# Reordering the prologue: weight scaling and U turns start first, and image 0's V turns move into the U loop, across the DMA, ScalarE, VectorE and TensorE streams

A Trainium2 kernel in raw Bass, reviewed for correctness before it was run.

## The reference

~~~python
import numpy as np
import jax
import jax.numpy as jnp
def _softmax(x, axis=-1):
    return jax.nn.softmax(x, axis=axis)
def _gelu(x):
    return jax.nn.gelu(x, approximate=True)
def _silu(x):
    return jax.nn.silu(x)
def _sigmoid(x):
    return jax.nn.sigmoid(x)
def _layernorm(x, axis=-1, eps=1e-5):
    m = jnp.mean(x, axis=axis, keepdims=True)
    v = jnp.var(x, axis=axis, keepdims=True)
    return (x - m) / jnp.sqrt(v + eps)
def _scatter_add(tgt, idx, src, axis=0):
    return tgt.at[idx].add(src)
def _segment_sum(src, seg, n):
    return jax.ops.segment_sum(src, seg, n)
kernel_name = 'mk_metaformer_d1_conv_nchw256_713bdd'
def setup_inputs(seed: int = 0):
    np.random.seed(seed)
    _w = jnp.asarray
    def _rec_inputs():
        import jax
        import jax.numpy as jnp
        _gk = jax.random.key(seed)
        x = -0.0006537 + 1.001 * jax.random.normal(jax.random.fold_in(_gk, 1), (4, 256, 48, 48), jnp.float32)
        return x
    x = _rec_inputs()
    def _L0_conv_setup():
        import jax, jax.numpy as jnp
        import numpy as np
        from jax import lax
        BN_EPS = 1e-05
        DIL = 2
        PAD = 6
        K = 7
        def _attn_kernel(x, w1, b1, w2, b2, bn_gamma, bn_beta, bn_mean, bn_var):
            k = lax.conv_general_dilated(x, w1, window_strides=(1, 1), padding=[(PAD, PAD), (PAD, PAD)], rhs_dilation=(DIL, DIL), dimension_numbers=('NCHW', 'OIHW', 'NCHW'))
            k = jax.nn.relu(k + b1[None, :, None, None])
            k = lax.conv_general_dilated(k, w2, window_strides=(1, 1), padding='VALID', dimension_numbers=('NCHW', 'OIHW', 'NCHW')) + b2[None, :, None, None]
            inv = bn_gamma * lax.rsqrt(bn_var + BN_EPS)
            k = k * inv[None, :, None, None] + (bn_beta - bn_mean * inv)[None, :, None, None]
            k = jax.nn.relu(k)
            return jax.nn.softmax(k, axis=1)
        key = jax.random.key(seed)
        ks = jax.random.split(key, 8)
        B, C, H, W = (4, 256, 48, 48)
        x = jax.random.normal(ks[0], (B, C, H, W), dtype=jnp.float32)
        w1 = jax.random.normal(ks[1], (128, C, 7, 7), dtype=jnp.float32) * 0.02
        b1 = jax.random.normal(ks[2], (128,), dtype=jnp.float32) * 0.02
        w2 = jax.random.normal(ks[3], (49, 128, 1, 1), dtype=jnp.float32) * 0.05
        b2 = jax.random.normal(ks[4], (49,), dtype=jnp.float32) * 0.02
        bn_gamma = jnp.ones((49,), dtype=jnp.float32)
        bn_beta = jnp.zeros((49,), dtype=jnp.float32)
        bn_mean = jnp.zeros((49,), dtype=jnp.float32)
        bn_var = jnp.ones((49,), dtype=jnp.float32)
        return {'x': x, 'w1': w1, 'b1': b1, 'w2': w2, 'b2': b2, 'bn_gamma': bn_gamma, 'bn_beta': bn_beta, 'bn_mean': bn_mean, 'bn_var': bn_var}
    _L0_conv_all = _L0_conv_setup()
    _L0_conv_in = {k: v for k, v in _L0_conv_all.items() if k in ('w1', 'b1', 'w2', 'b2', 'bn_gamma', 'bn_beta', 'bn_mean', 'bn_var', )}
    del _L0_conv_all
    def _L0_ffn_setup():
        import math
        import jax, jax.numpy as jnp
        import numpy as np
        CAPACITY_FACTOR = 1.25
        TOP_K = 2
        LN_EPS = 1e-05
        def _layer_norm(x, gamma, beta):
            mu = jnp.mean(x, axis=-1, keepdims=True)
            var = jnp.var(x, axis=-1, keepdims=True)
            return (x - mu) * jax.lax.rsqrt(var + LN_EPS) * gamma + beta
        key = jax.random.key(seed)
        ks = jax.random.split(key, 4)
        B, S, D, F, E = (8, 4096, 256, 512, 8)
        x = jax.random.normal(ks[0], (B, S, D), dtype=jnp.float32)
        Wr = jax.random.normal(ks[1], (D, E), dtype=jnp.float32) / np.sqrt(D)
        br = jnp.zeros((E,), jnp.float32)
        W1 = jax.random.normal(ks[2], (E, D, F), dtype=jnp.float32) / np.sqrt(D)
        b1 = jnp.zeros((E, F), jnp.float32)
        W2 = jax.random.normal(ks[3], (E, F, D), dtype=jnp.float32) / np.sqrt(F)
        b2 = jnp.zeros((E, D), jnp.float32)
        gamma = jnp.ones((D,), jnp.float32)
        beta = jnp.zeros((D,), jnp.float32)
        return {'x': x, 'Wr': Wr, 'br': br, 'W1': W1, 'b1': b1, 'W2': W2, 'b2': b2, 'gamma': gamma, 'beta': beta}
    _L0_ffn_all = _L0_ffn_setup()
    _L0_ffn_in = {k: v for k, v in _L0_ffn_all.items() if k in ('Wr', 'br', 'W1', 'b1', 'W2', 'b2', 'gamma', 'beta', )}
    del _L0_ffn_all
    return {
        "x": x,
        "L0_conv_w1": _L0_conv_in["w1"],
        "L0_conv_b1": _L0_conv_in["b1"],
        "L0_conv_w2": _L0_conv_in["w2"],
        "L0_conv_b2": _L0_conv_in["b2"],
        "L0_conv_bn_gamma": _L0_conv_in["bn_gamma"],
        "L0_conv_bn_beta": _L0_conv_in["bn_beta"],
        "L0_conv_bn_mean": _L0_conv_in["bn_mean"],
        "L0_conv_bn_var": _L0_conv_in["bn_var"],
        "L0_ffn_Wr": _L0_ffn_in["Wr"],
        "L0_ffn_br": _L0_ffn_in["br"],
        "L0_ffn_W1": _L0_ffn_in["W1"],
        "L0_ffn_b1": _L0_ffn_in["b1"],
        "L0_ffn_W2": _L0_ffn_in["W2"],
        "L0_ffn_b2": _L0_ffn_in["b2"],
        "L0_ffn_gamma": _L0_ffn_in["gamma"],
        "L0_ffn_beta": _L0_ffn_in["beta"],
    }
def reference(x, L0_conv_w1, L0_conv_b1, L0_conv_w2, L0_conv_b2, L0_conv_bn_gamma, L0_conv_bn_beta, L0_conv_bn_mean, L0_conv_bn_var, L0_ffn_Wr, L0_ffn_br, L0_ffn_W1, L0_ffn_b1, L0_ffn_W2, L0_ffn_b2, L0_ffn_gamma, L0_ffn_beta):
    import jax
    import jax.numpy as jnp
    def _L0_conv_ref(x, w1, b1, w2, b2, bn_gamma, bn_beta, bn_mean, bn_var):
        import jax, jax.numpy as jnp
        import numpy as np
        from jax import lax
        BN_EPS = 1e-05
        DIL = 2
        PAD = 6
        K = 7
        def _attn_kernel(x, w1, b1, w2, b2, bn_gamma, bn_beta, bn_mean, bn_var):
            k = lax.conv_general_dilated(x, w1, window_strides=(1, 1), padding=[(PAD, PAD), (PAD, PAD)], rhs_dilation=(DIL, DIL), dimension_numbers=('NCHW', 'OIHW', 'NCHW'))
            k = jax.nn.relu(k + b1[None, :, None, None])
            k = lax.conv_general_dilated(k, w2, window_strides=(1, 1), padding='VALID', dimension_numbers=('NCHW', 'OIHW', 'NCHW')) + b2[None, :, None, None]
            inv = bn_gamma * lax.rsqrt(bn_var + BN_EPS)
            k = k * inv[None, :, None, None] + (bn_beta - bn_mean * inv)[None, :, None, None]
            k = jax.nn.relu(k)
            return jax.nn.softmax(k, axis=1)
        B, C, H, W = x.shape
        attn = _attn_kernel(x, w1, b1, w2, b2, bn_gamma, bn_beta, bn_mean, bn_var)
        xp = jnp.pad(x, ((0, 0), (0, 0), (PAD, PAD), (PAD, PAD)))
        out = jnp.zeros_like(x)
        for p in range(K * K):
            ki, kj = divmod(p, K)
            oi, oj = (ki * DIL, kj * DIL)
            patch = xp[:, :, oi:oi + H, oj:oj + W]
            out = out + patch * attn[:, p][:, None, :, :]
        return out
    def _L0_ffn_ref(x, Wr, br, W1, b1, W2, b2, gamma, beta):
        import math
        import jax, jax.numpy as jnp
        import numpy as np
        CAPACITY_FACTOR = 1.25
        TOP_K = 2
        LN_EPS = 1e-05
        def _layer_norm(x, gamma, beta):
            mu = jnp.mean(x, axis=-1, keepdims=True)
            var = jnp.var(x, axis=-1, keepdims=True)
            return (x - mu) * jax.lax.rsqrt(var + LN_EPS) * gamma + beta
        B, S, D = x.shape
        E = Wr.shape[1]
        N = B * S
        K = TOP_K
        logits = jnp.mean(x, axis=1) @ Wr + br
        routing_weights = jax.nn.softmax(logits, axis=-1)
        capacity = float(math.ceil(N * CAPACITY_FACTOR / E))
        expected_loads = routing_weights.sum(axis=0) * (N / B)
        scale = jnp.where(expected_loads > capacity, capacity / expected_loads, 1.0)
        routing_weights = jax.nn.softmax(routing_weights * scale, axis=-1)
        rw_tok = jnp.broadcast_to(routing_weights[:, None, :], (B, S, E)).reshape(N, E)
        top_w, top_i = jax.lax.top_k(rw_tok, K)
        top_w = jax.nn.softmax(top_w, axis=-1)
        xf = x.reshape(N, D)
        h = jax.nn.gelu(jnp.einsum('nd,edf->enf', xf, W1) + b1[:, None, :], approximate=False)
        y = jnp.einsum('enf,efd->end', h, W2) + b2[:, None, :]
        w_dense = jnp.zeros((N, E), x.dtype).at[jnp.arange(N)[:, None], top_i].add(top_w)
        out = jnp.einsum('ne,end->nd', w_dense, y).reshape(B, S, D)
        out = _layer_norm(out + x, gamma, beta)
        return out
    def _gn(v, G=32, eps=1e-5):
        B_, C_, H_, W_ = v.shape
        g = v.reshape(B_, G, C_ // G, H_, W_)
        m = jnp.mean(g, axis=(2, 3, 4), keepdims=True)
        s = jnp.var(g, axis=(2, 3, 4), keepdims=True)
        return ((g - m) / jnp.sqrt(s + eps)).reshape(v.shape)
    def _ln_c(v, eps=1e-6):
        m = jnp.mean(v, axis=1, keepdims=True)
        s = jnp.var(v, axis=1, keepdims=True)
        return (v - m) / jnp.sqrt(s + eps)
    def _ln_t(v, eps=1e-5):
        m = jnp.mean(v, axis=-1, keepdims=True)
        s = jnp.var(v, axis=-1, keepdims=True)
        return (v - m) / jnp.sqrt(s + eps)
    def _to_tokens(v):
        B_, C_, H_, W_ = v.shape
        return v.reshape(B_, C_, H_ * W_).transpose(0, 2, 1)
    def _from_tokens(t, like):
        B_, C_, H_, W_ = like.shape
        return t.transpose(0, 2, 1).reshape(B_, C_, H_, W_)
    x = x + _L0_conv_ref(_ln_c(x), L0_conv_w1, L0_conv_b1, L0_conv_w2, L0_conv_b2, L0_conv_bn_gamma, L0_conv_bn_beta, L0_conv_bn_mean, L0_conv_bn_var)
    t = _to_tokens(x)
    t = t + _L0_ffn_ref(_ln_t(t), L0_ffn_Wr, L0_ffn_br, L0_ffn_W1, L0_ffn_b1, L0_ffn_W2, L0_ffn_b2, L0_ffn_gamma, L0_ffn_beta)
    x = _from_tokens(t, x)
    return x
_drawn_inputs = setup_inputs
def setup_inputs(seed=0):
    import zlib
    import numpy as np
    out = dict(_drawn_inputs(seed))
    spreads = {'L0_conv_bn_gamma': (1.0, 0.2),
     'L0_conv_bn_beta': (0.0, 0.564),
     'L0_conv_bn_mean': (0.0, 0.768),
     'L0_conv_bn_var': (1.0, 0.6),
     'L0_ffn_br': (0.0, 0.1),
     'L0_ffn_b1': (0.0, 0.377),
     'L0_ffn_b2': (0.0, 0.1),
     'L0_ffn_gamma': (1.0, 0.2),
     'L0_ffn_beta': (0.0, 0.1)}
    factors = {'L0_conv_b1': 23.538, 'L0_conv_b2': 8.0, 'L0_ffn_Wr': 8.0}
    for name, (base, spread) in spreads.items():
        noise = np.random.default_rng([zlib.crc32(name.encode()), seed]).standard_normal(out[name].shape)
        drawn = base * np.exp(spread * noise) if base else spread * noise
        out[name] = jnp.asarray(drawn.astype(out[name].dtype))
    for name, factor in factors.items():
        out[name] = (out[name] * factor).astype(out[name].dtype)
    return out
~~~

## The kernel before

This version passed the check below.

Parts that the change does not touch are left out, as marked.

~~~python
from contextlib import ExitStack
import concourse.bass as bass
from concourse import mybir
from concourse.bass import ds
ALU = mybir.AluOpType
ACT = mybir.ActivationFunctionType
F32 = mybir.dt.float32
F32R = mybir.dt.float32r
F16 = mybir.dt.float16
BF16 = mybir.dt.bfloat16
U32 = mybir.dt.uint32
AX = mybir.AxisListType
P = 128
B, C, HH, WW = 4, 256, 48, 48
KS = 7
ROWS = [3, 0, 1, 2, 4, 5, 6]
TAPS = KS * KS
SIDE = HH // 2
IMGS = B * 4
PIX = SIDE * SIDE
N = IMGS * PIX
SB = N // B
CC = C // P
CMID = 128
TR = 4
TT = TR * SIDE
NT = SIDE // TR
BI = IMGS // B
MO = 6
TILES = SIDE // MO
POINTS = [p for a in (1.0, 0.625, 1.5, 0.375, 3.0) for p in (a, -a)] + [0.0]
NP = len(POINTS) + 1
PAIRS = (NP - 2) // 2
ROWT = SIDE * TILES
BW = BI * ROWT
VCOLS = NP * TR * TILES
V_TURNS = CC * NT // 2
OG = 16
W_IN_V = 5
DATA_BITS, TAP_BITS = 11, 14
ATT_SCALE = 1024.0
EPAD = 66
LN_STEPS = 2 * NT + 2
LN_SLOT = {0: 1, 3: 2, 6: 3, 9: 4}
SPLIT_SLOT = {2: 1, 5: 2, 8: 3, 11: 4}
Y_STEPS = 2 + 8 * (PAIRS - 1) + 2
SHIFTED, NORMED, SM_STEPS = (3, 6, 16, 26), (13, 23, 33, 40), 40
SM_EACH = 10
CENTRE = TAPS // 2
BN_STEPS = 6
THIRDS = (0, 64, 96)
SIG_STEPS = 7
EXPERTS = 8
B2_UNITS = 2
UNITS_1, UNITS = EXPERTS + 1, 2 * EXPERTS + 1 + B2_UNITS
STAGES, UNITS_SLOT = 3, {2: 2, 3: 3, 4: 3, 5: 3, 6: 4, 7: 2, 8: 2}
SUMS_AT = 448
# ... lines 58 to 121 left out
BROWS = 5
TB = BROWS * SIDE
NB = -(-SIDE // BROWS)
TL = PIX - (NB - 1) * TB
BLK = 3
R = KS // 2
EDGE = [w for w in range(SIDE) if w < R or w >= SIDE - R]
HHS = [(d, h) for d in (-1, 0, 1) for h in range(BROWS) if h - R < BROWS * (d + 1) and h + R >= BROWS * d]
XB = 4
SBANKS, OBANKS = 3, 3
EARLY = IMGS - BI
GROUPS = ((0, EARLY, 8), (EARLY, BI, SIDE))
EARLY_SLOTS = {(7, 0): 4, (7, 1): 4, (8, 0): 4, (8, 1): 4, (9, 0): 3, (9, 1): 3, (10, 0): 3, (10, 1): 3, (11, 0): 3, (11, 1): 2}
LATE_SLOTS = {8: 2, 9: 3, 10: 3, 11: 3}
TURN_AT = {2: 0, 4: 1, 5: 2, 6: 3}
STATS_AT = {8: 0, 11: 1, 14: 2}
SHIFTS = 64
T_SUMS = (NB + 1) // 2
T_STEPS = 2 * NB + 2
TSB = 4
ADDED = 1
def window(d, h, w):
    return TB * d - SIDE * (h - R) - (w - R)
G0 = -min(window(d, h, SIDE - 1) for d, h in HHS)
GW = G0 + max(window(d, h, 0) for d, h in HHS) + P
LO = 64
MAP = NB * TB
FILED = IMGS - 2 * BI
def spread_table():
    import numpy as np
    g = np.zeros((P, len(EDGE) + 1, GW), np.float16)
    for v, w in enumerate([SIDE // 2] + EDGE):
        for ki in range(KS):
            for kj in range(KS):
                if 0 <= w + kj - R < SIDE:
                    g[[ki * KS + kj, LO + ki * KS + kj], v, SIDE * ki + kj + G0] = 1
    return g
def mix_phase(nc, xt, w1g, b1, w2, b2, bn_gamma, bn_beta, bn_mean, bn_var, ident_d, spread_d, data_d, tap_d, xs_d, attn_d, ln_d, t_d, stat_d,
              mean, ident, const_loads, experts, largest, wsum):
    PIECES = CC * KS
    OGS = CMID // OG
    PAIRS_OG = OGS // 2
    U_TURNS = PAIRS_OG * PIECES // 2
    U_PAIR = PIECES // 2
    MAGS_FIRST, MAGS_THEN = (1, 4), (1, 3)
    LN_PARTS, NORM_PARTS = {1: 0, 2: 1, 3: 2}, {0: 0, 2: 1, 4: 2}
    XHI_AT, SPREAD_AT, BN_AT, LN_BACK_AT = 5, 4, 2, 5
    XBUFS = 3
    POOL_SET = 3
    BACK = [float(v) for v in toom_tables()[2]]
    with ExitStack() as ctx:
        def sb(name, shape, dt):
            return ctx.enter_context(nc.sbuf_tensor(name, shape, dt))
        def ps(name, shape):
            return ctx.enter_context(nc.psum_tensor(name, shape, F32))
        def sem(name):
            return ctx.enter_context(nc.semaphore(name))
        U = sb("U", [P, NP, 2, PIECES, CMID], F16)
        V = sb("V", [P, 2, 2, NP, CC, BI, ROWT], F16)
        xall = sb("xa", [P, XBUFS, NT, C], F32)
        xa = xall[0:TT]
        work = sb("work", [P, 12 * BW + 2 * MAP], F32)
        E = sb("E", [TT, BI, NT * TAPS + EPAD - TAPS], F32)
        xs_all = sb("xs1", [P, 2 * NT * 2 * C], F16)
        xs = xs_all[0:TT, :].rearrange("p (s t a c) -> p s t a c", s=2, t=NT, a=2)
        stage = [xs_all[:, k * 4 * C * 2:(k + 1) * 4 * C * 2].bitcast(F32) for k in range(STAGES)]
        spare = sb("spare", [1, 1], F32)
        Td = sb("Td", [TT, 2, VCOLS], F16)
        Gt = sb("Gt", [OG * KS, NP * OG], F32)
        st = sb("st", [TT, 2, NT, 6], F32)
        mv = sb("mv", [TT, 2, NT, 2], F32)
        ve = sb("ve", [TT, 2, NT], F32)
        nmean = sb("nmean1", [TT, IMGS, NT], F32)
        sized = sb("sized", [TT, IMGS, NT], F32)
        sizes = sb("sizes", [TT, IMGS, NT], F32)
# ... lines 197 to 229 left out
        UP = 2 * PIECES * CMID
# ... lines 231 to 234 left out
        G_COLS = (GW * (len(EDGE) + 1) + 7) // 8 * 8
        G = Uf[:, 0:GW * (len(EDGE) + 1)].rearrange("p (v x) -> p v x", x=GW)
# ... lines 237 to 248 left out
        XT = 2 * NB * C
        acc = Uf[0:TB, at + 2 * XT:at + 2 * XT + 4 * (B - ADDED) * C].bitcast(F32).rearrange("p (b a c) -> p b a c", a=2, c=C)
        X_HOMES = [at, at + XT, (NP - 3) * UP, (NP - 2) * UP]
        X = [Uf[0:TB, h:h + XT].rearrange("p (t a c) -> p a t c", a=2, t=NB) for h in X_HOMES]
        X_rows = [Uf[0:TB, h:h + XT].rearrange("p (t x) -> p t x", t=NB) for h in X_HOMES]
        G_FREE, A_FREE, X_FREE = 1, 6, [-(-(h + XT) // UP) for h in X_HOMES]
# ... lines 255 to 269 left out
        par_loaded = sem("par_loaded")
        tab_loaded = sem("tab_loaded")
        tap_loaded = sem("tap_loaded")
        id_loaded = sem("id_loaded")
        mags_spread = sem("mags_spread")
# ... lines 275 to 346 left out
        ITEMS = [(g, d, h, k) for g, (_, _, slot) in enumerate(GROUPS) for d, h in HHS for k in range(SIDE // slot)]
        NU, NE = len(ITEMS), sum(EARLY_SLOTS.values())
# ... lines 349 to 381 left out
        def u_out(a, u):
            pair, piece = u // U_PAIR, 2 * (u % U_PAIR)
            return U[:, :, a, piece:piece + 2, 2 * pair * OG:2 * (pair + 1) * OG].rearrange("p k z n -> p z k n")
        def u_in(u):
            banks = pA if u % 2 else pM[:, 0:2]
            return banks[:, :, 0:BW].rearrange("p z (k n) -> p z k n", n=2 * OG)
        def v_place(m):
            n, j = m // V_TURNS, m % V_TURNS
            return n, j // (V_TURNS // CC), j % (V_TURNS // CC)
        def v_out(hl, m):
            n, c, g = v_place(m)
# ... lines 393 to 422 left out
        def sizes_bank(b):
            return pL[0:TT, 304:304 + BI * NT * (1 if b < B - 1 else 2)]
        def third(k):
            return range(k * NT // 3, (k + 1) * NT // 3)
        def unit(u):
            ew1, eb1, ew2, eb2 = experts
            here = stage[u % STAGES]
            if u in (EXPERTS, UNITS_1 + EXPERTS, UNITS_1 + EXPERTS + 1):
                if u == EXPERTS:
                    return eb1.rearrange("e p f -> p e f"), here[:, 0:EXPERTS * 4].rearrange("p (e f) -> p e f", e=EXPERTS)
                part, h = EXPERTS // B2_UNITS, u - UNITS_1 - EXPERTS
                return eb2.rearrange("(h e) c -> h (e c)", e=part)[h:h + 1].broadcast_to([P, part * C]), here[:, 0:part * C]
            e, w = (u, ew1) if u < EXPERTS else (u - UNITS_1, ew2)
            return w[e].rearrange("(f p) c -> p f c", p=P), here.rearrange("p (f c) -> p f c", f=w.shape[1] // P)
        def load_w(eng, g):
            eng.dma_start(wst[g], w1g[g * OG * KS:(g + 1) * OG * KS, :]).then_inc(w_loaded[g], 16)
        block = ctx.enter_context(nc.Block())
        @block.sync
        def _(sp):
            def load_x(n):
                s = n % XBUFS
                if n >= XBUFS:
                    sp.wait_ge(xlo_split, n - XBUFS + 1)
                src = xt[n * PIX:(n + 1) * PIX, :].rearrange("(t p) c -> p t c", p=TT)
                sp.dma_start(xa[:, s], src).then_inc(x_loaded[s], 16)
            def store_xs(n):
                sp.wait_ge(xlo_split, n + 1)
                dst = xs_d[n * PIX:(n + 1) * PIX].rearrange("(t p) a c -> p t (a c)", p=TT)
                sp.dma_start(dst, xs[:, n % 2].rearrange("p t a c -> p t (a c)")).then_inc(xs_stored[n % 2], 16)
            def store_attn(n):
                sp.wait_ge(alo_ready, 2 * (n + 1))
                sp.dma_start(attn_d[:, :, n * MAP:(n + 1) * MAP], aTs[:, n % 2]).then_inc(at_stored[n % 2], 16)
            load_x(0)
            sp.dma_start(Td[:, :, :], data_d).then_inc(tab_loaded, 16)
            load_x(1)
            sp.dma_start(Gt[:, :], tap_d).then_inc(tap_loaded, 16)
            sp.dma_start(ident[:, :], ident_d).then_inc(id_loaded, 16)
            for g in range(2):
                load_w(sp, g)
            load_x(2)
            for g in range(2, OGS):
                load_w(sp, g)
            sp.dma_start(w2s, w2).then_inc(par_loaded, 16)
            for k, v in enumerate((b2, bn_gamma, bn_beta, bn_mean, bn_var)):
                sp.dma_start(bnp[:, k:k + 1], v).then_inc(par_loaded, 16)
            sp.dma_start(b1s[:, :], b1).then_inc(par_loaded, 16)
            for i in range(BI):
                store_xs(i)
                load_x(i + XBUFS)
            for b in range(B):
                n, last = BI * (b + 1), BI * (b - 1)
                for i in range(BI):
                    if b < B - 1:
                        store_xs(n + i)
                    if 0 < b < B - 1:
                        store_attn(last + i)
                    if n + i + XBUFS < IMGS:
                        load_x(n + i + XBUFS)
            def load_back(n):
                if n >= XB:
                    sp.wait_ge(o_ready, T_SUMS * (n - XB + 1))
                else:
                    sp.wait_ge(m_ready, NP * (B - 1) + X_FREE[n])
                at = n * PIX
                whole = xs_d[at:at + (NB - 1) * TB].rearrange("(t p) a c -> p t (a c)", p=TB)
                sp.dma_start(X_rows[n % XB][:, 0:NB - 1], whole).then_inc(x_back[n % XB], 16)
                sp.dma_start(X_rows[n % XB][0:TL, NB - 1], xs_d[at + (NB - 1) * TB:at + PIX].rearrange("p a c -> p (a c)")
                             ).then_inc(x_back[n % XB], 16)
# ... lines 491 to 515 left out
            for s in range(2):
                sp.wait_ge(xs_stored[s], 16 * IMGS // 2)
            sp.wait_ge(v_turned, V_TURNS * IMGS)
            for u in range(UNITS):
                if u >= STAGES:
# ... lines 521 to 539 left out
        def _(pool):
# ... lines 541 to 577 left out
            pool.wait_ge(xlo_split, IMGS)
            pool.wait_ge(v_turned, V_TURNS * IMGS)
            nc.gpsimd.memset(aT[0][32:LO], 0.0).then_inc(maps_cleared, 1)
            pool.wait_ge(maps_cleared, 1)
# ... lines 582 to 596 left out
        def _(act):
            def normalise_x(n, strips=range(NT)):
                act.wait_ge(rstd_step, 2 * (n + 1))
                for t in strips:
                    last = nc.scalar.activation(xa[:, n % XBUFS, t, :], xa[:, n % XBUFS, t, :], ACT.Identity,
                                                bias=shift[:, n % 2, t:t + 1], scale=rstd[:, n % 2, t:t + 1])
                if NT - 1 in strips:
                    last.then_inc(xn_ready, 1)
            def magnitude(g):
                act.wait_ge(w_loaded[g], 16)
                if g > 0:
                    act.wait_ge(mag_ready, g)
                nc.scalar.activation(spots[0:OG * KS, 0:KS * C // OG, :], wst[g].rearrange("p (r n) -> p r n", n=OG), ACT.Abs,
                                     accum_out=mags[:, g:g + 1]).then_inc(mag_ready, 1)
            def v_high(m):
                b = m // (BI * V_TURNS)
                act.wait_ge(v_turned, m + 1)
                if b >= 2:
# ... lines 615 to 634 left out
            def a_high(b, i):
# ... lines 636 to 642 left out
                for h in range(2):
                    act.wait_ge(aT_ready, 2 * n + h + 1)
                    nc.scalar.copy(map_to(n, 0, h), map_from(b, i, h)).then_inc(ahi_ready, 1)
            def x_high(n):
                act.wait_ge(xn_ready, n + 1)
                if n >= 2:
                    act.wait_ge(xs_stored[n % 2], 16 * (n // 2))
                    act.wait_ge(v_turned, V_TURNS * (n - 1))
                nc.scalar.copy(xs[:, n % 2, :, 0, :], xa[:, n % XBUFS]).then_inc(xhi_split, 1)
            def evict(n):
                if n == 0:
                    act.wait_ge(ln_ready, 2)
                    act.wait_ge(m_ready, NP * B)
                if n >= TSB:
                    act.wait_ge(t_stored[n % TSB], 32 * (n // TSB))
                    act.wait_ge(t_step, (n - TSB + 1) * T_STEPS)
                    if n - TSB < ADDED * BI:
                        act.wait_ge(tokens_summed, n - TSB + 1)
                    else:
                        act.wait_ge(acc_step, NB * (n - TSB - ADDED * BI + 1))
                for t in range(NB):
                    rows, at = rows_of(t), t * IMGS + n
                    if t % 2 == 0:
                        act.wait_ge(o_ready, T_SUMS * n + t // 2 + 1)
                    nc.scalar.activation(ts_[n % TSB][0:rows, t, :], pM[0:rows, (T_SUMS * n + t // 2) % OBANKS, t % 2 * C:(t % 2 + 1) * C],
                                         ACT.Identity, bias=lnT[0:rows, 1, at:at + 1], scale=lnT[0:rows, 0, at:at + 1]).then_inc(t_made, 1)
            def spread_high(items):
                for u in items:
                    act.wait_ge(spread, u + 1)
                    if u == 0:
                        act.wait_ge(m_ready, NP * (B - 1))
                        act.wait_ge(a_zeroed, 2)
                    if u == NE:
                        act.wait_ge(m_ready, NP * B)
                        act.wait_ge(a_zeroed, 4)
                    nc.scalar.copy(spread_to(0, u), spread_from(u)).then_inc(ahi_spread, 1)
            normalise_x(0)
            x_high(0)
            normalise_x(1)
            for j in range(V_TURNS):
                v_high(j)
                if j in MAGS_FIRST:
                    magnitude(MAGS_FIRST.index(j))
            x_high(1)
            for pair in range(PAIRS_OG):
                for j in range(U_PAIR):
                    u_high(U_PAIR * pair + j)
                    if j < V_TURNS and pair + 1 < BI:
                        v_high(V_TURNS * (pair + 1) + j)
                    if j in MAGS_THEN and pair + 1 < PAIRS_OG:
                        magnitude(2 * (pair + 1) + MAGS_THEN.index(j))
                    if j in NORM_PARTS and pair + 2 <= BI:
                        normalise_x(pair + 2, third(NORM_PARTS[j]))
                    if j == XHI_AT and pair + 2 <= BI:
                        x_high(pair + 2)
            for b in range(B):
                for k in range(NP):
                    m = V_TURNS * BI * (b + 1) + 2 * k
                    if b < B - 1:
                        v_high(m)
                    if b == 0 and k == 1:
                        act.wait_ge(w2_turned, 2)
                        nc.scalar.copy(w2T[:, :], pL[:, 0:TAPS]).then_inc(w2_ready, 1)
                    if k in SPLIT_SLOT and BI * (b + 1) + SPLIT_SLOT[k] < IMGS:
                        x_high(BI * (b + 1) + SPLIT_SLOT[k])
                    if 0 < b < B - 1 and 4 <= k < 4 + BI:
                        a_high(b - 1, k - 4)
                    if b > 0 and k == 0:
                        for i in range(BI):
                            relu(b - 1, i)
                    if k % 2 == 1 and k // 2 < PAIRS:
                        copy_m(b, k // 2)
                    if LN_SLOT.get(k - 1) is not None and BI * (b + 1) + LN_SLOT[k - 1] < IMGS:
                        normalise_x(BI * (b + 1) + LN_SLOT[k - 1])
                    if b < B - 1:
                        v_high(m + 1)
                    if b > 0 and 1 <= k <= BI:
                        exp(b - 1, k - 1)
                    if b == B - 1:
                        if 2 <= k < 2 + BI:
                            a_high(b - 1, k - 2)
                        spread_high(early_items(k, 0))
                        if k < NP - 1:
# ... lines 726 to 737 left out
        def _(dve):
            tt, stt = nc.vector.tensor_tensor, nc.vector.scalar_tensor_tensor
            Et = E[:, :, 0:NT * TAPS].rearrange("p i (t k) -> p i t k", k=TAPS)
            def ln_stats(n, strips):
                s = Steps(dve, ln_step, n, LN_STEPS, strips[0])
                dve.wait_ge(x_loaded[n % XBUFS], 16 * (n // XBUFS + 1))
                for t in strips:
                    s.did(nc.vector.bn_stats(st[:, n % 2, t, :], xa[:, n % XBUFS, t, :]))
            def ln(n, strips=range(NT)):
                i = n % 2
                ln_stats(n, strips)
                s = Steps(dve, ln_step, n, LN_STEPS, NT)
                s.settle()
# ... lines 751 to 757 left out
                s.at(LN_STEPS)
            def v_low(m):
                dve.wait_ge(vhi_ready, m + 1)
                tt(v_out(1, m), v_in(m), v_out(0, m), ALU.subtract).then_inc(vlo_ready, 1)
            def u_low(u):
                dve.wait_ge(uhi_ready, u + 1)
                tt(u_out(1, u), u_in(u), u_out(0, u), ALU.subtract).then_inc(u_ready, 1)
            def spread_mags(pair):
                if pair == 0:
                    dve.wait_ge(id_loaded, 16)
                for a in range(2):
                    dve.wait_ge(mag_ready, 2 * pair + a + 1)
                    nc.vector.tensor_scalar(dg[:, a, :], ident[0:OG * KS, 0:OG * KS], mags[:, 2 * pair + a:2 * pair + a + 1], None,
                                            ALU.mult).then_inc(mags_spread, 1)
            def tap_scale(pair):
                s = Steps(dve, sig_step, pair, SIG_STEPS)
                t, mine = sg[:, pair], slice(2 * pair * OG, 2 * (pair + 1) * OG)
# ... lines 775 to 786 left out
                if pair == 0:
                    dve.wait_ge(tap_loaded, 16)
                if pair >= 2:
                    dve.wait_ge(u_turned, U_PAIR * (pair - 1))
                s.did(nc.vector.tensor_scalar(Gs[:, pair % 2, :], Gt[:, :], t[0:OG * KS, 3:4], None, ALU.mult))
                s.did(nc.vector.tensor_copy(back_w[mine, :], t[mine, 2:3]))
                s.at(SIG_STEPS)
# ... lines 794 to 822 left out
            def shift_logits(b, i):
                s = Steps(dve, sm_step, b, SM_STEPS, shifted(b, i) - b * SM_STEPS - 3)
                L = l_bank(b, i)[0:TT, 0:NT * TAPS].rearrange("p (t k) -> p t k", t=NT)
# ... lines 826 to 853 left out
            def a_low(b, i):
                n = BI * b + i
                for h in range(2):
                    dve.wait_ge(ahi_ready, 2 * n + h + 1)
                    tt(map_to(n, 1, h), map_from(b, i, h), map_to(n, 0, h), ALU.subtract).then_inc(alo_ready, 1)
            def x_low(n):
                dve.wait_ge(xhi_split, n + 1)
                tt(xs[:, n % 2, :, 1, :], xa[:, n % XBUFS], xs[:, n % 2, :, 0, :], ALU.subtract).then_inc(xlo_split, 1)
# ... lines 862 to 921 left out
                    nc.vector.tensor_tensor(spread_to(1, u), spread_from(u), spread_to(0, u),
                                            ALU.subtract).then_inc(alo_spread, 1)
            def split_bias():
                s = Steps(dve, bias_split, 0, 1)
                dve.wait_ge(w2_turned, 2)
                dve.wait_ge(w2_ready, 1)
                found = pL[:, P:P + TAPS]
                s.did(nc.vector.memset(bias_ones[0:64], 1.0 / 64))
                s.did(nc.vector.memset(bias_ones[64:P], 1.0 / 32))
                for k, first in enumerate(THIRDS):
                    rows = slice(first, P)
                    part = (found if k == 0 else bsplit)[rows]
                    s.did(nc.vector.tensor_copy(bias_rows[rows], part[:, None, :].broadcast_to([P - first, NT, TAPS])))
                    s.settle()
                    if k < 2:
                        left = slice(THIRDS[k + 1], P)
                        s.did(tt(bsplit[left], (found if k == 0 else bsplit)[left], bias_rows[left, 0, :], ALU.subtract))
                        s.settle()
            def bn_scales():
                s = Steps(dve, bn_step, 0, BN_STEPS, 2)
                dve.wait_ge(bn_rstd, 1)
                s.did(tt(bnp[:, 7:8], bnp[:, 6:7], bnp[:, 1:2], ALU.mult))
                s.settle()
                s.did(nc.vector.tensor_scalar(w2s, w2s, bnp[:, 7:8], None, ALU.mult))
                s.did(stt(bnp[:, 0:1], bnp[:, 0:1], bnp[:, 7:8], bnp[:, 2:3], ALU.mult, ALU.add))
                s.settle()
                s.did(nc.vector.tensor_scalar(w2T[0:TAPS, :], ident[0:TAPS, 0:TAPS], bnp[:, 0:1], None, ALU.mult))
                s.at(BN_STEPS)
            ln(0)
            ln(1)
            x_low(0)
            for j in range(V_TURNS):
                v_low(j)
                if j in (1, 3):
                    ln_stats(2, third(j // 2))
            spread_mags(0)
            tap_scale(0)
            x_low(1)
            ln(2, third(2))
            for pair in range(PAIRS_OG):
                for j in range(U_PAIR):
                    if j == U_PAIR - 1 and pair + 1 < PAIRS_OG:
                        tap_scale(pair + 1)
                    u_low(U_PAIR * pair + j)
                    if j < V_TURNS and pair + 1 < BI:
                        v_low(V_TURNS * (pair + 1) + j)
                    if j in LN_PARTS and pair + 3 <= BI:
                        if LN_PARTS[j] < 2:
                            ln_stats(pair + 3, third(LN_PARTS[j]))
                        else:
                            ln(pair + 3, third(2))
                    if j == SPREAD_AT and pair + 1 < PAIRS_OG:
                        spread_mags(pair + 1)
                    if pair == 0 and j == 0:
                        dve.wait_ge(par_loaded, 16 * 7)
                        s = Steps(dve, bn_step, 0, BN_STEPS)
                        s.did(nc.vector.tensor_scalar(bnp[:, 5:6], bnp[:, 4:5], 1e-5, None, ALU.add))
                        s.did(tt(bnp[:, 0:1], bnp[:, 0:1], bnp[:, 3:4], ALU.subtract))
                    if pair == 0 and j == BN_AT:
                        bn_scales()
                if pair + 2 <= BI:
                    x_low(pair + 2)
            for b in range(B):
                for k in range(NP):
                    m = V_TURNS * BI * (b + 1) + 2 * k
                    if b < B - 1:
                        v_low(m)
                    if k in SPLIT_SLOT and BI * (b + 1) + SPLIT_SLOT[k] < IMGS:
                        x_low(BI * (b + 1) + SPLIT_SLOT[k])
                    if 0 < b < B - 1 and 4 <= k < 4 + BI:
                        a_low(b - 1, k - 4)
                    if k == 0 and b > 0:
                        y_end(b - 1, 1)
                    if b == 0 and k == 2:
                        split_bias()
                    if b == 0 and k == 1:
                        nc.vector.tensor_copy(order[:, :].rearrange("p (r o t) -> p r o t", r=TR, o=MO),
                                              ident[0:TT, 0:TT].rearrange("p (r t o) -> p r o t", r=TR, o=MO)).then_inc(order_made, 1)
                    if b > 0 and k == 0:
                        take_sizes(b)
                    if b == B - 1 and k == 0:
                        take_ln()
                    if b == B - 1 and k == LN_BACK_AT:
                        take_ln_back()
                    first = early_items(k, 0) if b == B - 1 else ()
                    if b == B - 1 and 1 <= k <= BI:
                        shift_logits(b - 1, k - 1)
                    if k % 2 == 0 and k > 0:
                        y_points(b, k // 2 - 1, first)
                    if k == NP - 1:
# ... lines 1012 to 1016 left out
                    if LN_SLOT.get(k) is not None and BI * (b + 1) + LN_SLOT[k] < IMGS:
                        ln(BI * (b + 1) + LN_SLOT[k])
                    if b < B - 1:
                        v_low(m + 1)
                    if b == B - 1:
                        if 1 <= k <= BI:
# ... lines 1023 to 1071 left out
        def _(pe):
            def turn_v(m):
                n, c, g = v_place(m)
                if m % V_TURNS == 0:
                    pe.wait_ge(xlo_split, n + 1)
                if m >= 2:
                    pe.wait_ge(vlo_ready, m - 1)
                for r in range(2):
                    for a, d in ((0, 0), (0, 1), (1, 0)):
                        last = nc.tensor.matmul(v_in(m)[:, :, r * TR * TILES:(r + 1) * TR * TILES],
                                                xs[:, n % 2, 2 * g + r, a, c * P:(c + 1) * P], Td[:, d, :],
                                                start=(a + d == 0), stop=(a == 1))
                last.then_inc(v_turned, 1)
            def turn_u(u):
                pair = u // U_PAIR
                if u % U_PAIR == 0:
                    pe.wait_ge(sig_step, SIG_STEPS * (pair + 1))
                if u >= 2:
                    pe.wait_ge(u_ready, u - 1)
                for z in range(2):
                    piece = 2 * (u % U_PAIR) + z
                    c, row = piece // KS, ROWS[piece % KS]
                    for a in range(2):
# ... lines 1095 to 1109 left out
            def conv(b, k, c):
                g = NP * b + k
                if c == 0:
                    if k == 0:
                        pe.wait_ge(vlo_ready, V_TURNS * BI * (b + 1))
                    if g >= 3:
                        pb, pk = (g - 3) // NP, (g - 3) % NP
# ... lines 1117 to 1130 left out
            def logits(b, i):
# ... lines 1132 to 1135 left out
                    pe.wait_ge(sm_step, shifted(b - 1, BI - 1))
                elif i > 0 and b < B - 1:
                    pe.wait_ge(sm_step, shifted(b, i - 1))
                elif i > 1:
                    pe.wait_ge(sm_step, shifted(b, i - 2))
                L = l_bank(b, i)[0:TT, 0:NT * TAPS]
                nc.tensor.matmul(L, bias_ones[:, :], bias_rows[:, :, :].rearrange("p t k -> p (t k)"),
                                 start=True, stop=False)
                for t in range(NT):
                    at = i * PIX + t * TT
                    last = nc.tensor.matmul(L[:, t * TAPS:(t + 1) * TAPS], ydata[:, at:at + TT], w2T[:, :],
                                            start=False, stop=(t == NT - 1))
                last.then_inc(logits_ready, 1)
            def turn_a(b, i):
                n = BI * b + i
                pe.wait_ge(sm_step, normed(b, i))
                if b == B - 1 and i == 2:
                    pe.wait_ge(sm_step, shifted(b, BI - 1))
                elif b == B - 1 and i == 3:
                    pe.wait_ge(alo_ready, 2 * (n - 1))
                elif n > 0:
                    pe.wait_ge(alo_ready, 2 * n)
                for h, strips in enumerate((range(NT - 1), range(NT - 1, NT))):
                    for t in strips:
                        at = t * TAPS
                        last = nc.tensor.transpose(a_bank(b, i, h)[0:EPAD, t % (NT - 1) * TT:(t % (NT - 1) + 1) * TT],
                                                   E[:, i, at:at + EPAD], ident[0:TT, 0:TT])
                    last.then_inc(aT_ready, 1)
            pe.wait_ge(tab_loaded, 16)
            pe.wait_ge(set_up, POOL_SET)
            for j in range(V_TURNS):
                turn_v(j)
            bound(0)
            for pair in range(PAIRS_OG):
                for j in range(U_PAIR):
                    turn_u(U_PAIR * pair + j)
                    if j < V_TURNS and pair + 1 < BI:
                        turn_v(V_TURNS * (pair + 1) + j)
                    if j == U_PAIR - 2 and pair + 1 < PAIRS_OG:
                        bound(pair + 1)
                if pair == 0:
                    pe.wait_ge(bn_step, BN_STEPS)
                    nc.tensor.transpose(pL[:, 0:TAPS], w2s, ident[0:TAPS, 0:TAPS]).then_inc(w2_turned, 1)
                    nc.tensor.matmul(pL[0:P, P:P + TAPS], ones[0:TAPS, 0:P], w2T[0:TAPS, :],
                                     start=True, stop=True).then_inc(w2_turned, 1)
            pe.wait_ge(u_ready, U_TURNS)
            def spread_taps(u):
                g, d, h, k = ITEMS[u]
                (_, imgs, slot), (block_0, nb) = GROUPS[g], blocks_of(d, h)
                if u >= SBANKS:
                    pe.wait_ge(alo_spread, u - SBANKS + 1)
                for w in range(k * slot, (k + 1) * slot):
                    at = window(d, h, w) + G0
                    v = 1 + EDGE.index(w) if w in EDGE else 0
                    o = (w % slot) * imgs * nb
                    first = (h * SIDE + w % MO * TILES + w // MO) * NB + block_0
                    last = nc.tensor.matmul(spread_banks[u % SBANKS][:, o:o + imgs * nb], G[0:LO + TAPS, v, at:at + P],
                                            aT[g][0:LO + TAPS, :, first:first + nb], start=True, stop=True)
                last.then_inc(spread, 1)
            def attend(n):
                pe.wait_ge(x_back[n % XB], 32 * (n // XB + 1))
                g = 0 if n < EARLY else 1
                for u in range(T_SUMS):
                    e = T_SUMS * n + u - OBANKS
                    if e >= 0:
                        pe.wait_ge(t_made, e // T_SUMS * NB + min(2 * (e % T_SUMS) + 2, NB))
# ... lines 1202 to 1239 left out
            def turn_ln():
                pe.wait_ge(size_step, 2 * IMGS)
                pe.wait_ge(vlo_ready, V_TURNS * IMGS)
                for w, numbers in enumerate((sized, nmean)):
                    last = nc.tensor.transpose(pV[0:IMGS * NT, 0, w * TT:(w + 1) * TT], numbers[:, :, :].rearrange("p n t -> p (n t)"),
# ... lines 1245 to 1258 left out
            for b in range(B):
                for k in range(NP):
                    for c in range(CC):
                        if b < B - 1:
                            turn_v(V_TURNS * BI * (b + 1) + 2 * k + c)
                        conv(b, k, c)
                        if b == 1 and k + c == 0:
                            pe.wait_ge(w2_ready, 1)
                            pe.wait_ge(bias_split, 7)
                        if b > 0 and k + c == 0:
                            turn_sizes(b)
                        if b == B - 1 and c == 0 and k in (0, LN_BACK_AT):
                            (turn_ln_back if k else turn_ln)()
                        if b == B - 1 and c == 0 and 2 <= k < 2 + BI:
                            turn_a(b - 1, k - 2)
                        if b == B - 1 and (k, c) == min(EARLY_SLOTS):
# ... lines 1275 to 1278 left out
                            pe.wait_ge(sm_step, shifted(b - 1, BI - 1))
                            pe.wait_ge(vlo_ready, V_TURNS * IMGS)
                        if b == B - 1:
                            for u in early_items(k, c):
# ... lines 1283 to 1318 left out
TOPK, FH = 2, 512
FB = FH // P
CAPACITY = float(-(-N * 5 // (4 * EXPERTS)))
CT = 3
CN = CT * P
CHUNKS = SB // CN
JB = TOPK * FB
R_STEPS = 21
TBUFS = CHUNKS
NBUFS = CHUNKS
AHEAD = 4
HBUFS, GBUFS = 3, JB
XSLOTS, XAHEAD = 4, 3
X_SCALE = 32.0
TOP = 2.0 ** 13
V1, HB, V2, W1_UP, G_UP, W2_UP, W1_DOWN, Y_DOWN, B2_UP, NSC = range(10)
SC_STEPS = 11
B2_TOP = 2.0 ** 5
Z_VE = 3 * CT + 1
Z_ALL = 5 * CT + 1
def ffn_phase(nc, mean, wsum, consts, t_d, stat_d, ew1, eb1, ew2, eb2, gamma, beta, out):
    ident, wrs, brs = consts
    with ExitStack() as ctx:
        def sb(name, shape, dt):
            return ctx.enter_context(nc.sbuf_tensor(name, shape, dt))
        def sem(name):
            return ctx.enter_context(nc.semaphore(name))
# ... lines 1346 to 1386 left out
        pT = ctx.enter_context(nc.psum_tensor("pT", [P, CC, 512], F32))
        pH = ctx.enter_context(nc.psum_tensor("pH", [P, HBUFS, 512], F32))
        pY = ctx.enter_context(nc.psum_tensor("pY", [P, CT, 512], F32))
# ... lines 1390 to 1825 left out
def program(nc, xt, w1g, b1, w2, b2, bn_gamma, bn_beta, bn_mean, bn_var, wr, br, ew1, eb1, ew2, eb2,
            gamma, beta, ident_d, spread_d, data_d, tap_d, out):
    xs_d = nc.dram_tensor("xs_scratch", (N, 2, C), F16, kind="Internal").ap()
    attn_d = nc.dram_tensor("attn_scratch", (TAPS, 2, FILED * MAP), F16, kind="Internal").ap()
    ln_d = nc.dram_tensor("ln_scratch", (2, N), F32, kind="Internal").ap()
    t_d = nc.dram_tensor("t_scratch", (N, C), F32, kind="Internal").ap()
    stat_d = nc.dram_tensor("stat_scratch", (2 * B, SB), F32, kind="Internal").ap()
    with ExitStack() as ctx:
        def sb(name, shape):
            return ctx.enter_context(nc.sbuf_tensor(name, shape, F32))
# ... lines 1836 to 1838 left out
        const_loads = [(wrs[:, :, :], wr.rearrange("(c p) e -> p c e", p=P)), (brs[:, :], br)]
        mix_phase(nc, xt, w1g, b1, w2, b2, bn_gamma, bn_beta, bn_mean, bn_var, ident_d, spread_d, data_d, tap_d, xs_d, attn_d, ln_d, t_d, stat_d,
                  mean, ident, const_loads, (ew1, eb1, ew2, eb2), largest, wsum)
        ffn_phase(nc, mean, wsum, consts, t_d, stat_d, ew1, eb1, ew2, eb2, gamma, beta, out)
def kernel(**inputs):
# ... lines 1844 to 1875 left out
    args = [nc.dram_tensor(f"in_{k}", v.shape, mybir.dt.from_np(v.dtype), kind="ExternalInput").ap()
            for k, v in arrays.items()]
    out = nc.dram_tensor("out_0", (N, C), F32, kind="ExternalOutput").ap()
# ... lines 1879 to 1883 left out
~~~

## The change

The prologue used to normalise, split and turn image 0 before any U turn. The new order loads the identity and the first two weight groups first, measures their magnitudes and starts the U turns at once. The V turns of image `pair` then run inside U pair `pair`, one step behind, so all four pairs carry V work instead of three. Normalising, splitting and layer-norm statistics shift by one image to match, and the batch-norm scales move from step 2 to step 4.

~~~diff
--- before.py
+++ after.py
@@ -162,11 +162,12 @@
     OGS = CMID // OG
     PAIRS_OG = OGS // 2
     U_TURNS = PAIRS_OG * PIECES // 2
     U_PAIR = PIECES // 2
-    MAGS_FIRST, MAGS_THEN = (1, 4), (1, 3)
+    MAGS_THEN = (1, 3)
+    V_LATE = U_PAIR - V_TURNS
     LN_PARTS, NORM_PARTS = {1: 0, 2: 1, 3: 2}, {0: 0, 2: 1, 4: 2}
-    XHI_AT, SPREAD_AT, BN_AT, LN_BACK_AT = 5, 4, 2, 5
+    XHI_AT, SPREAD_AT, BN_AT, LN_BACK_AT = 5, 4, 4, 5
     XBUFS = 3
     POOL_SET = 3
     BACK = [float(v) for v in toom_tables()[2]]
     with ExitStack() as ctx:
@@ -451,15 +452,15 @@
                 sp.dma_start(dst, xs[:, n % 2].rearrange("p t a c -> p t (a c)")).then_inc(xs_stored[n % 2], 16)
             def store_attn(n):
                 sp.wait_ge(alo_ready, 2 * (n + 1))
                 sp.dma_start(attn_d[:, :, n * MAP:(n + 1) * MAP], aTs[:, n % 2]).then_inc(at_stored[n % 2], 16)
-            load_x(0)
-            sp.dma_start(Td[:, :, :], data_d).then_inc(tab_loaded, 16)
-            load_x(1)
-            sp.dma_start(Gt[:, :], tap_d).then_inc(tap_loaded, 16)
             sp.dma_start(ident[:, :], ident_d).then_inc(id_loaded, 16)
             for g in range(2):
                 load_w(sp, g)
+            load_x(0)
+            sp.dma_start(Gt[:, :], tap_d).then_inc(tap_loaded, 16)
+            sp.dma_start(Td[:, :, :], data_d).then_inc(tab_loaded, 16)
+            load_x(1)
             load_x(2)
             for g in range(2, OGS):
                 load_w(sp, g)
             sp.dma_start(w2s, w2).then_inc(par_loaded, 16)
@@ -675,27 +676,24 @@
                     if u == NE:
                         act.wait_ge(m_ready, NP * B)
                         act.wait_ge(a_zeroed, 4)
                     nc.scalar.copy(spread_to(0, u), spread_from(u)).then_inc(ahi_spread, 1)
+            for g in range(2):
+                magnitude(g)
             normalise_x(0)
-            x_high(0)
-            normalise_x(1)
-            for j in range(V_TURNS):
-                v_high(j)
-                if j in MAGS_FIRST:
-                    magnitude(MAGS_FIRST.index(j))
-            x_high(1)
             for pair in range(PAIRS_OG):
                 for j in range(U_PAIR):
                     u_high(U_PAIR * pair + j)
-                    if j < V_TURNS and pair + 1 < BI:
-                        v_high(V_TURNS * (pair + 1) + j)
+                    if pair + j == 0:
+                        x_high(0)
+                    if j >= V_LATE:
+                        v_high(V_TURNS * pair + j - V_LATE)
                     if j in MAGS_THEN and pair + 1 < PAIRS_OG:
                         magnitude(2 * (pair + 1) + MAGS_THEN.index(j))
-                    if j in NORM_PARTS and pair + 2 <= BI:
-                        normalise_x(pair + 2, third(NORM_PARTS[j]))
-                    if j == XHI_AT and pair + 2 <= BI:
-                        x_high(pair + 2)
+                    if j in NORM_PARTS:
+                        normalise_x(pair + 1, third(NORM_PARTS[j]))
+                    if j == XHI_AT:
+                        x_high(pair + 1)
             for b in range(B):
                 for k in range(NP):
                     m = V_TURNS * BI * (b + 1) + 2 * k
                     if b < B - 1:
@@ -946,31 +944,26 @@
                 s.did(stt(bnp[:, 0:1], bnp[:, 0:1], bnp[:, 7:8], bnp[:, 2:3], ALU.mult, ALU.add))
                 s.settle()
                 s.did(nc.vector.tensor_scalar(w2T[0:TAPS, :], ident[0:TAPS, 0:TAPS], bnp[:, 0:1], None, ALU.mult))
                 s.at(BN_STEPS)
+            spread_mags(0)
             ln(0)
+            tap_scale(0)
             ln(1)
-            x_low(0)
-            for j in range(V_TURNS):
-                v_low(j)
-                if j in (1, 3):
-                    ln_stats(2, third(j // 2))
-            spread_mags(0)
-            tap_scale(0)
-            x_low(1)
-            ln(2, third(2))
             for pair in range(PAIRS_OG):
                 for j in range(U_PAIR):
                     if j == U_PAIR - 1 and pair + 1 < PAIRS_OG:
                         tap_scale(pair + 1)
                     u_low(U_PAIR * pair + j)
-                    if j < V_TURNS and pair + 1 < BI:
-                        v_low(V_TURNS * (pair + 1) + j)
-                    if j in LN_PARTS and pair + 3 <= BI:
+                    if pair + j == 0:
+                        x_low(0)
+                    if j >= V_LATE:
+                        v_low(V_TURNS * pair + j - V_LATE)
+                    if j in LN_PARTS and pair + 2 <= BI:
                         if LN_PARTS[j] < 2:
-                            ln_stats(pair + 3, third(LN_PARTS[j]))
+                            ln_stats(pair + 2, third(LN_PARTS[j]))
                         else:
-                            ln(pair + 3, third(2))
+                            ln(pair + 2, third(2))
                     if j == SPREAD_AT and pair + 1 < PAIRS_OG:
                         spread_mags(pair + 1)
                     if pair == 0 and j == 0:
                         dve.wait_ge(par_loaded, 16 * 7)
@@ -978,10 +971,9 @@
                         s.did(nc.vector.tensor_scalar(bnp[:, 5:6], bnp[:, 4:5], 1e-5, None, ALU.add))
                         s.did(tt(bnp[:, 0:1], bnp[:, 0:1], bnp[:, 3:4], ALU.subtract))
                     if pair == 0 and j == BN_AT:
                         bn_scales()
-                if pair + 2 <= BI:
-                    x_low(pair + 2)
+                x_low(pair + 1)
             for b in range(B):
                 for k in range(NP):
                     m = V_TURNS * BI * (b + 1) + 2 * k
                     if b < B - 1:
@@ -1160,18 +1152,17 @@
                         at = t * TAPS
                         last = nc.tensor.transpose(a_bank(b, i, h)[0:EPAD, t % (NT - 1) * TT:(t % (NT - 1) + 1) * TT],
                                                    E[:, i, at:at + EPAD], ident[0:TT, 0:TT])
                     last.then_inc(aT_ready, 1)
-            pe.wait_ge(tab_loaded, 16)
             pe.wait_ge(set_up, POOL_SET)
-            for j in range(V_TURNS):
-                turn_v(j)
             bound(0)
             for pair in range(PAIRS_OG):
                 for j in range(U_PAIR):
                     turn_u(U_PAIR * pair + j)
-                    if j < V_TURNS and pair + 1 < BI:
-                        turn_v(V_TURNS * (pair + 1) + j)
+                    if pair == 0 and j == V_LATE:
+                        pe.wait_ge(tab_loaded, 16)
+                    if j >= V_LATE:
+                        turn_v(V_TURNS * pair + j - V_LATE)
                     if j == U_PAIR - 2 and pair + 1 < PAIRS_OG:
                         bound(pair + 1)
                 if pair == 0:
                     pe.wait_ge(bn_step, BN_STEPS)
~~~

## The check

The check is the build for the chip, then a run in the instruction-level simulator with its race detector on. The run must end, and the outputs must be finite and agree with the reference within bounds. The ways it can end:

A. it passes
B. a data race: two accesses to the same memory (SBUF, PSUM or DRAM) that nothing orders, a PSUM bank conflict among them
C. a semaphore race: a wait that different increments can meet, or an increment or clear that is not ordered with a wait and can change what the wait sees
D. deadlock or hang: instructions wait on each other for ever, whether the build finds the cycle, the simulator stops, or the run times out
E. NaN or inf turns up in an output or on the way
F. wrong values: finite, but they differ from the reference by more than the check allows
G. a read of memory that was never written or still holds another tile's data, or an access out of bounds
H. the build refuses the kernel: no space, an operand or instruction that the hardware rules do not allow, or a check of the builder such as low-precision accumulation
I. the chip stops the program with an error

## The review, before the run

Constants: V_TURNS = 6, U_PAIR = 7, V_LATE = 1, PAIRS_OG = BI = 4, U_TURNS = 28.

**Trip counts.** `V_TURNS * pair + j - V_LATE` gives m = 0..23 in order on TensorE, ScalarE and VectorE, and the main loop resumes at m = 24. `normalise_x` covers 0, then 1..4. `x_high` and `x_low` cover 0, then 1..4. `ln` covers 0, 1, then 2..4 under `pair + 2 <= BI`. `LN_SLOT` and `SPLIT_SLOT` then resume at image 5. Totals match the old version, so every later absolute threshold still holds.

**Start-up cycle.** `magnitude(0)` and `magnitude(1)` wait only on `w_loaded`, which SP issues without a wait. `spread_mags(0)` needs those and `id_loaded`. `bound(0)` needs the pool set-up and the spread, and `tap_scale(0)` follows. `turn_u(0)` waits `sig_step` 7. `turn_v(0)` waits `xlo_split` 1, set by `x_low(0)` after `u_low(0)`, which needs `x_high(0)` after `u_high(0)`. None of these waits on a later V turn.

**Steady state.** `turn_u(u)` needs `u_low(u-2)` and `turn_v(m)` needs `v_low(m-2)`, both two steps earlier on VectorE. Magnitudes at j = 1 and 3 feed `spread_mags` at 4, `bound` at 5 and `tap_scale` at 6. `x_low(pair+1)` at the end of a pair needs `x_high` at j = 5, which needs the last normalising third at j = 4. That third needs `ln(pair+1)`, finished one pair earlier or before the loop.

**Batch norm.** The old order forces the unshown reciprocal root to come after image 1's and before image 3's rstd on the pool. Now `ln(2)` ends at j = 3, and `bn_scales` waits at j = 4. `BN_AT = 2` could have blocked before `ln(2)` if the pool serves image 2 first; 4 closes that. TensorE waits `bn_step` 6 only after pair 0.

**xs double buffer.** `x_high(n)` waits `v_turned >= 6*(n-1)` and `xs_stored`. For n = 4 that is 18 turns, finished in pair 2, and 32 on slot 0, from `store_xs(2)` after `x_low(2)` in pair 1.

**xa ring.** `load_x(3)` and `load_x(4)` wait `xlo_split` 1 and 2. Their statistics run in pairs 1 and 2, after those splits.

**Two-deep ve/rstd/shift.** `ln(n)` still finishes after `x_low(n-2)`: `ln(2)` after `x_low(0)`, `ln(3)` after `x_low(1)`, `ln(4)` after `x_low(2)`. If the hidden pool code waits for `ln(n)`, that orders the reuse of `rstd` and `shift` behind ScalarE's reads transitively.

**Tables.** `Td` is guarded by the moved `tab_loaded` wait before the first `turn_v`, `Gt` by `tap_loaded`. Moving the loads is safe, since each has its own semaphore.

**V half 1 and work as weight staging.** V turn 24 is still behind all U turns in TensorE order. `conv(0,0)` waits for 24 `vlo_ready`, now delivered at the end of pair 3.

**Early magnitudes.** They used to follow the pool set-up through `v_turned`; now they do not. A pool memset on `mags` or `spots` would race. `mags` is fully written by `accum_out` and `spots` looks like discarded output, so no initialisation seems needed.

**Least trusted place.** It is the PSUM bank of the unshown `bound`. At j = 5 it now follows an even V turn, where it used to follow an odd one, and an extra V turn runs at j = 6. If it shared a V bank, TensorE would write while `v_high` reads; the Trainium skill's "PSUM — Partial Sum Buffer" says same-bank, same-quadrant access by two engines collides. `u_in` uses only `pM[:, 0:2]` and `pA`, and `evict` shows `pM` has three banks, so `pM[:, 2]` is free and the likely home. The V and U banks themselves stay guarded by `vlo_ready` and `u_ready`.

Arithmetic, shapes and dtypes are unchanged, and the removed `MAGS_FIRST` has no visible use left.

Chances: A 0.80, B 0.09, C 0.01, D 0.05, E 0.01, F 0.02, G 0.01, H 0.01, I 0.00.

Forecast: A.

## The result

The version passed the check.

## An earlier try

An earlier version of this change deadlocked:

~~~text
DeadlockException: Deadlock detected!
simulate(): machine quiescent with 66 timeline(s) still parked — deadlock:
  core 0 I-1589: parked on SemWait { wait: SyncWait { sync_type: semaphore, id: 121, ant_name: Some("bn_rstd"), wait_mode: sem_ge_imm, wait_value: Some(1), wait_reg: None }, receive_overhead_ns: 7 }
  core 0 I-1591: parked on DeviceAcquire { device: Engine { engine: DVE, component: WAIT_STAGE }, role: OTHER, parts: DeviceParts { mask: 65535, mode: 0 } }
  core 0 I-1592: parked on DeviceAcquire { device: Engine { engine: DVE, component: WAIT_STAGE }, role: OTHER, parts: DeviceParts { mask: 65535, mode: 0 } }
  core 0 I-1594: parked on DeviceAcquire { device: Engine { engine: DVE, component: WAIT_STAGE }, role: OTHER, parts: DeviceParts { mask: 65535, mode: 0 } }
  core 0 I-1596: parked on DeviceAcquire { device: Engine { engine: DVE, component: WAIT_STAGE }, role: OTHER, parts: DeviceParts { mask: 65535, mode: 0 } }
  core 0 I-1598: parked on DeviceAcquire { device: Engine { engine: DVE, component: WAIT_STAGE }, role: OTHER, parts: DeviceParts { mask: 65535, mode: 0 } }
[cut]
~~~

From that version to this one:

~~~diff
--- before.py
+++ after.py
@@ -160,19 +160,19 @@
               mean, ident, const_loads, experts, largest, wsum):
     PIECES = CC * KS
     OGS = CMID // OG
     PAIRS_OG = OGS // 2
     U_TURNS = PAIRS_OG * PIECES // 2
     U_PAIR = PIECES // 2
     MAGS_THEN = (1, 3)
     V_LATE = U_PAIR - V_TURNS
     LN_PARTS, NORM_PARTS = {1: 0, 2: 1, 3: 2}, {0: 0, 2: 1, 4: 2}
-    XHI_AT, SPREAD_AT, BN_AT, LN_BACK_AT = 5, 4, 2, 5
+    XHI_AT, SPREAD_AT, BN_AT, LN_BACK_AT = 5, 4, 4, 5
     XBUFS = 3
     POOL_SET = 3
     BACK = [float(v) for v in toom_tables()[2]]
     with ExitStack() as ctx:
         def sb(name, shape, dt):
             return ctx.enter_context(nc.sbuf_tensor(name, shape, dt))
         def ps(name, shape):
             return ctx.enter_context(nc.psum_tensor(name, shape, F32))
         def sem(name):
~~~

## Which parts matter

Each of these was run through the same check:

- the change without its part at lines 455 to 462 (from `load_x(0)`) of the kernel before: passed the check
- the change without its part at lines 1164 to 1173 (from `pe.wait_ge(tab_loaded, 16)`) of the kernel before: deadlocked ("DeadlockException: Deadlock detected! / simulate(): machine quiescent with 55 timeline(s) still parked — deadlock: /   core 0 I-1536: parked on SemWait { wait: SyncWait { sync_type: semaphore, id: 115, ant_name: Some("bound_ready"), wait_mode: sem_ge_imm, wait_value: Some(1), wait_reg: None }, receive_overhead_ns: 7 }")

## Why

Two deadlocks decide most of this. In both, work was moved while a wait that depends on it stayed in its old place.

**The batch-norm wait.** With `BN_AT` = 2, VectorE's order in pair 0 is:
- j = 0: `u_low(0)`, `x_low(0)`, then the first two batch-norm steps.
- j = 1: `u_low(1)`, `v_low(0)`, the first third of `ln_stats(2, ...)`.
- j = 2: `u_low(2)`, `v_low(1)`, the second third, then `bn_scales()` with `dve.wait_ge(bn_rstd, 1)`.
- j = 3: `ln(2, third(2))`, behind that wait.

The earlier try stopped with I-1589 parked on `bn_rstd` at 1 and other instructions queued behind DVE's wait stage. The code that raises `bn_rstd` is left out. The fitting explanation is an in-order stream that serves image 2's statistics before the batch-norm root. It waits for `ln(2)`, which stands after VectorE's wait for the root. In the kernel before, `ln(2, third(2))` ran ahead of the pair loop, so 2 was safe there.

At 4, `ln(2)` ends at j = 3 and the wait comes after it. `BN_AT` was the only difference, and this version passed. At 3 the wait would also follow `ln(2)`, since the `LN_PARTS` branch comes first; not run. TensorE's `pe.wait_ge(bn_step, BN_STEPS)` stands after pair 0, so j = 4 is early enough.

**The start-up order.** VectorE now runs `spread_mags(0)`, `ln(0)`, `tap_scale(0)`, and only after `u_low(0)` runs `x_low(0)`. TensorE runs `bound(0)`, `turn_u(0)`, `turn_u(1)`, `turn_v(0)`. No wait points backwards.

In the run without the TensorE part, TensorE keeps `turn_v(0)` ahead of `bound(0)`. There `turn_v(0)` waits for `xlo_split` 1, which comes from `x_low(0)`. On VectorE that stands behind `tap_scale(0)`, where the wait for the bound most likely sits. The bound is issued behind `turn_v(0)`. That run did park on `bound_ready` at 1.

A smaller slip of this kind is `x_low(0)` placed after `u_low(2)`. `turn_u(2)` stands behind `turn_v(0)` on TensorE, so both engines would stop. Not run.

**Indices.** `V_TURNS * pair + j - V_LATE` gives 0..23 on TensorE, ScalarE and VectorE. The main loop starts at 24, and the later absolute thresholds keep their meaning.

**xs halves.** From n = 2 on, `x_high(n)` waits for `xs_stored[n % 2]` and for `v_turned` at `V_TURNS * (n - 1)`. For n = 4 that is 18, reached at the end of pair 2. `x_high(4)` comes at j = 5 of pair 3.

**xa slots.** `load_x(3)` and `load_x(4)` wait for `xlo_split` 1 and 2, and their statistics run in pairs 1 and 2.

**Loads.** Each table has its own semaphore, and `pe.wait_ge(tab_loaded, 16)` moved to just before `turn_v(0)`. The version without the DMA reorder also passed, so the pass does not depend on that reorder.

The evidence does not settle the ScalarE or VectorE part alone, since neither was removed by itself. It does not show the order inside the left-out stream, the bank that `bound` uses, or any gain in time.

## On a chip

The pass says nothing of speed on a chip, where the new order would have to show its worth. The Trainium skill's "PSUM — Partial Sum Buffer" says that two engines on one bank and quadrant at the same time raise an error and can return wrong data. The V and U banks are ordered by `vlo_ready` and `u_ready` in the code; for the bank of `bound` only the simulator's pass speaks.

## The review in hindsight

The forecast was right. The deciding step was the batch-norm paragraph: "`BN_AT = 2` could have blocked before `ln(2)` if the pool serves image 2 first; 4 closes that." The earlier try hung on `bn_rstd`, as that sentence warned it could. The review bounded the order of the left-out stream from the old schedule and marked image 2 as open. The lines shown allow no more than that.

The start-up paragraph was also sound, except that `magnitude(1)` waits for `mag_ready` at 1 from `magnitude(0)` as well, which is earlier on the same engine. It followed `bound(0)`, `tap_scale(0)`, `turn_u(0)`, `x_low(0)` and `turn_v(0)` in order, which is the chain that closes into a cycle when TensorE keeps its old order.

The place named as least trusted was the bank of `bound`. The runs put the narrow margin elsewhere, at the place of the `bn_rstd` wait and at TensorE's start. The bank worry rested on left-out code and is answered only by the pass. Putting the root on the pool was an assumption, but the argument needs only some in-order stream.

## What to carry to other kernels

When work is moved earlier or later in one engine's stream, list every wait left in place and check that what its signaller needs still stands before it. A position constant such as `BN_AT` can be right only relative to a neighbour that has moved. Move the matching parts of all engines together: here TensorE's old order with the other engines' new order deadlocked, while the old order of DMA issue, where each of the moved loads had its own guarded semaphore, passed.
